# A change to a kernel

A Trainium2 kernel in raw Bass for eight cores. Each change is traced through the code before it is run; then its result is given, and at the end why.

## The inputs

From the reference program:

~~~python
kernel_name = 'mk_prb_d1_jaxref_1024_2764e6'
~~~

The reference program's inputs, by name, type and shape, before any split over the cores:

~~~text
L0_attn_x: float32 [8, 4096, 1024]
L0_attn_W_in: float32 [4192, 1024]
L0_attn_W_dt: float32 [2048, 64]
L0_attn_b_dt: float32 [2048]
L0_attn_A_log: float32 [2048, 16]
L0_attn_D: float32 [2048]
L0_attn_conv_w: float32 [2048, 1, 4]
L0_attn_conv_b: float32 [2048]
L0_attn_W_out: float32 [1024, 2048]
L0_attn_ln_g: float32 [1024]
L0_attn_ln_b: float32 [1024]
L0_ffn_CB: float32 [1024, 1024]
L0_ffn_SCB: float32 [1024]
L0_ffn_bias: float32 [1024]
~~~

## The kernel

This version passes the check below. Parts that the changes do not touch are left out, as marked.

~~~python
import math
import numpy as np
from contextlib import ExitStack
import concourse.bass as bass
import concourse.mybir as mybir
from concourse.bass_utils import run_bass_kernel_spmd
F32 = mybir.dt.float32
F32R = mybir.dt.float32r
BF16 = mybir.dt.bfloat16
AF = mybir.ActivationFunctionType
ALU = mybir.AluOpType
L, D, DI, NS, RK = 4096, 1024, 2048, 16, 64
NJ = DI // 128
NK = D // 128
T = 1024
NW = L // T
NTB = T // 128
NSTEP = NW * NJ
NG = NSTEP * NS
NB = NG // 4
NH = 4
LAG = 3
EPS = 1e-5
def build_nc():
    nc = bass.Bass("TRN2", target_bir_lowering=False)
    def din(name, shape):
        return nc.dram_tensor(name, shape, F32, kind="ExternalInput").ap()
    def dscr(name, shape, dtype):
        return nc.dram_tensor(name, shape, dtype, kind="Internal").ap()
# ... lines 30 to 42 left out
    out = nc.dram_tensor("out", [L, D], F32, kind="ExternalOutput").ap()
    h_WoU = dscr("h_WoU", [12, 128, 4 * 512], BF16)
    h_xnT = dscr("h_xnT", [128, NK, L], BF16)
    h_yg = dscr("h_yg", [128, NJ, L], BF16)
    h_Wx = dscr("h_Wx", [NJ, 128, NK * 128], BF16)
    h_Wz = dscr("h_Wz", [NJ, 128, NK * 128], BF16)
    h_dt = dscr("h_dt", [NW, 128, T], BF16)
    stk = ExitStack()
    ent = stk.enter_context
    with stk:
        def sem(name):
            return ent(nc.semaphore(name))
        def sb(name, shape, dtype):
            return ent(nc.sbuf_tensor(name, shape, dtype))
        pX, pY, pXS, pCV, pDT, pLN, pZ, pOU, pT = [sem(n) for n in (
            "pX", "pY", "pXS", "pCV", "pDT", "pLN", "pZ", "pOU", "pT")]
        aC, aE, aXS, aU, aDT, aZ, aYS, aOA, aOB, aST, aRS, aSM, aS2, aR2, aSQ, aV, aFR = [sem(n) for n in (
            "aC", "aE", "aXS", "aU", "aDT", "aZ", "aYS", "aOA", "aOB", "aST", "aRS", "aSM", "aS2", "aR2", "aSQ", "aV", "aFR")]
        vC, vS, vK, vTI, vXN, vBD, vR, vT2, vO = [sem(n) for n in (
            "vC", "vS", "vK", "vTI", "vXN", "vBD", "vR", "vT2", "vO")]
        gK, gHU, gDT, gDTU, gYG, gBD, gTI, gXN, gR, gT2, gO, gSEQ, gXB, gFF, gLN, gDD, gCD = [sem(n) for n in (
            "gK", "gHU", "gDT", "gDTU", "gYG", "gBD", "gTI", "gXN", "gR", "gT2", "gO", "gSEQ", "gXB", "gFF", "gLN", "gDD", "gCD")]
        qC, qCW, qWS, qXW, qXL, qLN, qWx, qWz = [sem(n) for n in (
            "qC", "qCW", "qWS", "qXW", "qXL", "qLN", "qWx", "qWz")]
        qWxs, qWzs, qWxl, qWzl, qDS, qDL = [sem(n) for n in ("qWxs", "qWzs", "qWxl", "qWzl", "qDS", "qDL")]
        qX1 = [sem("qX1a"), sem("qX1b"), sem("qX1c")]
        qT = [sem("qTa"), sem("qTb")]
        qXS = [sem("qXSa"), sem("qXSb")]
        qH = [sem("qHa"), sem("qHb"), sem("qHc"), sem("qHd")]
        qYS = [sem("qYSa"), sem("qYSb")]
        qDT = [sem("qDTa"), sem("qDTb")]
        qWO = [sem("qWO" + c) for c in "abcdef"]
# ... lines 75 to 83 left out
        identb = sb("identb", [128, 128], BF16)
# ... lines 85 to 88 left out
        Wpre = sb("Wpre", [128, NK, 160], BF16)
# ... lines 90 to 97 left out
        st1 = sb("st1", [128, NW * NTB, 4], F32)
        dtp = sb("dtp", [128, T], BF16)
        dte = sb("dte", [128, 128], BF16)
        CB = [sb("CB_a", [128, NTB, 2 * NS], BF16), sb("CB_b", [128, NTB, 2 * NS], BF16)]
        BD = sb("BD", [128, NS, NTB, 128], BF16)
        CD = sb("CD", [128, NS, NTB, 128], BF16)
        xs = sb("xs", [128, T + 4], F32R)
        hist = sb("hist", [128, NJ, 3], F32R)
        kdiag = sb("kdiag", [128, 4, 128], F32R)
# ... lines 107 to 110 left out
        dtuT = [sb("dtuT_a", [128, NTB, 128], BF16), sb("dtuT_b", [128, NTB, 128], BF16)]
        sz = [sb("sz_a", [128, T], BF16), sb("sz_b", [128, T], BF16)]
        dA = [sb("dA_" + c, [128, T], F32) for c in "abc"]
        hb = sb("hb", [128, NH, T], BF16)
        hT = [sb("hT_" + c, [128, NTB, 128], BF16) for c in "abcd"]
        carry = sb("carry", [128, NJ * NS], F32)
        ysb = sb("ysb", [128, T], F32)
        ygt = sb("ygt", [128, NJ, 128], BF16)
        xnt = sb("xnt", [128, NK, 128], BF16)
        xres = sb("xres", [128, D], F32)
        rr = sb("rr", [128, D], F32)
        ff = sb("ff", [128, D], F32)
        st2 = sb("st2", [128, 8], F32)
        pXt = [ent(nc.psum_tensor("pX_a", [128, T], F32)), ent(nc.psum_tensor("pX_b", [128, T], F32))]
        pYt = ent(nc.psum_tensor("pY_t", [128, T], F32))
        pM = ent(nc.psum_tensor("pM_t", [128, T], F32))
        M0, M1 = pM[:, 0:512], pM[:, 512:1024]
        block = ent(nc.Block())
        def ln1_step(s):
            if 2 <= s < 2 + NTB:
                return NTB + s - 2
            w, jj = divmod(s + 1, NJ)
            return (w + 1) * NTB + jj // 2 if 1 <= w < NW - 1 and jj % 2 == 0 else None
        def lnsmall_step(s):
            return ln1_step(s - 1)
        def o_step(s):
            return s - NJ if NJ <= s < NSTEP else None
        def ln2_step(s):
            q = o_step(s - 1)
            return q // 2 if q is not None and q % 2 == 1 else None
        def first_phase(s):
            if (s + 1) % NJ == 0:
                return ("x", s + 1) if s + 1 < NSTEP else (None, None)
            return "z", s
        def later_phase(s):
            if s % NJ == NJ - 2:
                return "z", s + 1
            return ("x", s + 2) if s + 2 < NSTEP else (None, None)
        NOQ = (NW - 1) * NJ
        NOT = NOQ // 2
        def tok(i):
            return slice(i * 128, (i + 1) * 128)
        def xin_of(i):
            return (ff, xres)[i % 2] if i < NTB else ff
        def xn_of(i):
            return (xn, sz[0])[i % 2] if i < NTB else xn
        def x1_wait(eng, i):
            if i < NTB:
                eng.wait_ge(qX1[i % 2], 16 * (i // 2 + 1))
            else:
                eng.wait_ge(qX1[2], 16 * (i - NTB + 1))
        def T_wait(eng, i):
            if i < NTB:
                eng.wait_ge(qT[i % 2], 16 * (i // 2 + 1))
            else:
                eng.wait_ge(qT[0], 16 * (NTB // 2 + i - NTB + 1))
        def yt_wait(eng, i):
            if i < NOT:
                eng.wait_ge(qYT[0], 16 * (i + 1))
            else:
                k = i - NOT
                eng.wait_ge(qYT[k % 2], 16 * ((NOT if k % 2 == 0 else 0) + k // 2 + 1))
        def x2_wait(eng, i):
            if i < NOT:
                eng.wait_ge(qX2[0], 16 * (i + 1))
            else:
                k = i - NOT
                eng.wait_ge(qX2[k % 2], 16 * ((NOT if k % 2 == 0 else 0) + k // 2 + 1))
        def wo_units(q):
            e = q % 2
            return [6 * e + r for r in range(6)] if q // 2 % 2 == 0 else [11 - 6 * e - r for r in range(6)]
        def o_half(q):
            return wo_units(q)[0] // 6
        def ff_first(q):
            return q // 2 % 2 == 0
# ... lines 186 to 202 left out
        def wo_tail(u):
            if u < 6:
                return wo[wo_slot[u]][:]
            k = u - 6
            return BD[:].rearrange("p a b c -> p (a b c)")[:, k * 2048:(k + 1) * 2048].rearrange("p (k o) -> p k o", o=512)
        @block.sync
        def _(sync):
# ... lines 210 to 217 left out
            for i in range(NTB):
                sync.wait_ge(vXN, i + 1)
                sync.dma_start_transpose(out=xnT[:, :, tok(i)], in_=xn_of(i)[:]).then_inc(qT[i % 2], 16)
                if i + 2 < NTB:
                    sync.dma_start(out=xin_of(i)[:], in_=x[tok(i + 2), :]).then_inc(qX1[i % 2], 16)
                T_wait(sync, i)
                sync.dma_start(out=h_xnT[:, :, tok(i)], in_=xnT[:, :, tok(i)]).then_inc(qXS[0], 16)
            def wo_load(l):
                if l >= len(wo_loads):
                    return
                unit, slot, use = wo_loads[l]
                if use is None:
                    sync.wait_ge(qWS, 16 * 12)
                else:
                    sync.wait_ge(pOU, use + 1)
                src = h_WoU[unit].rearrange("p (k o) -> p k o", o=512)
                sync.dma_start(out=wo[slot][:], in_=src).then_inc(qWO[slot], 16)
            def turn_h(g):
                sync.wait_ge(vS, g + 1)
                if g >= NH:
                    sync.wait_ge(pY, g - NH + 1)
                sync.dma_start_transpose(out=hT[g % NH][:], in_=hb[:, g % NH, :]).then_inc(qH[g % NH], 16)
            def wx_keep(p):
                if p < NJ:
                    sync.wait_ge(qWx, 16 * (p + 1))
                    sync.dma_start(out=h_Wx[p].rearrange("p (k c) -> p k c", c=128), in_=wx[:]).then_inc(qWxs, 16)
            def wz_keep(p):
                if p < NJ:
                    sync.wait_ge(qWz, 16 * (p + 1))
                    sync.dma_start(out=h_Wz[p].rearrange("p (k c) -> p k c", c=128), in_=wz[:]).then_inc(qWzs, 16)
            def wx_load(p):
                if NJ <= p < NSTEP:
                    sync.wait_ge(qWxs, 16 * NJ)
                    sync.wait_ge(pXS, 2 * p)
                    sync.dma_start(out=wx[:], in_=h_Wx[p % NJ].rearrange("p (k c) -> p k c", c=128)).then_inc(qWxl, 16)
            def wz_load(p):
                if NJ <= p < NSTEP:
                    sync.wait_ge(qWzs, 16 * NJ)
                    sync.wait_ge(pZ, 2 * p)
                    sync.dma_start(out=wz[:], in_=h_Wz[p % NJ].rearrange("p (k c) -> p k c", c=128)).then_inc(qWzl, 16)
            for s in range(-1, NSTEP):
                w, j = divmod(s, NJ)
                p = s + 1
                i = ln1_step(s - 1)
# ... lines 262 to 264 left out
                if i is not None:
                    sync.wait_ge(gXN, i - NTB + 1)
                    if i > NTB:
                        sync.wait_ge(pLN, i)
                        sync.wait_ge(qXS[1], 16 * (i - NTB))
                    sync.dma_start_transpose(out=xnTt[:], in_=xn[:]).then_inc(qT[0], 16)
                if s == -1:
                    wx_keep(0)
                for n in range(NS):
                    if s >= 0:
                        turn_h(16 * s + n)
                    if q is not None and q % 2 == 0 and n in (13, 15):
                        wo_load(6 + 3 * q + (n - 13) // 2)
                    if q is not None and q % 2 == 1 and n in (1, 4, 6, 8):
                        wo_load(6 + 3 * (q - 1) + {1: 2, 4: 3, 6: 4, 8: 5}[n])
                    if s == NJ - 1 and n in (5, 7, 9, 11, 13, 15):
                        wo_load((n - 5) // 2)
                    if q is not None and q % 2 == 0 and n == (7 if j == 0 else 1):
                        t = q // 2
                        if t >= 1:
                            sync.wait_ge(pOU, 6 * q)
                        if t % NTB == 0:
                            for k in range(2):
# ... lines 288 to 320 left out
                    if n == 12 and j == NJ - 2 and s >= 0 and w + 1 < NW:
                        sync.wait_ge(pZ, 2 * s + 4)
                        sync.wait_ge(qXS[1], 16 * NTB * (w + 1))
                        sync.dma_start(out=xnT[:], in_=h_xnT[:, :, (w + 1) * T:(w + 2) * T]).then_inc(qXW, 16)
                    if n == 14 and ts is not None:
                        sync.wait_ge(aSM, ts + 1)
                        sync.dma_start(out=h_dt[ts // NTB][:, tok(ts % NTB)], in_=dte[:]).then_inc(qDS, 16)
            sync.wait_ge(pX, NG)
            for u in (8, 9, 10, 11, 6, 7):
                sync.dma_start(out=wo_tail(u), in_=h_WoU[u].rearrange("p (k o) -> p k o", o=512)).then_inc(qWT, 16)
            for k in range(2):
                sync.wait_ge(qYS[k], 16 * (NSTEP // 2))
            sync.wait_ge(pOU, 6 * NOQ)
            sync.dma_start(out=ygt_tail[0], in_=h_yg[:, :, tok(NOT)]).then_inc(qYT[0], 16)
            sync.wait_ge(pY, NG)
            sync.dma_start(out=ygt_tail[1], in_=h_yg[:, :, tok(NOT + 1)]).then_inc(qYT[1], 16)
            for k in range(NTB):
                i = NOT + k
                if k + 2 < NTB:
                    sync.wait_ge(pT, 2 * k + 1)
                    sync.dma_start(out=ygt_tail[k % 2], in_=h_yg[:, :, tok(i + 2)]).then_inc(qYT[k % 2], 16)
                sync.wait_ge(vO, k + 1)
                sync.dma_start(out=out[tok(i), :], in_=out_tail[k % 2][:]).then_inc(qO[k % 2], 16)
# ... lines 344 to 347 left out
        def _(tensor):
            tensor.wait_ge(qCW, 32)
            tensor.wait_ge(vC, 1)
            def ln_small(i):
                src = xnT[:, :, tok(i)] if i < NTB else xnTt[:]
                ps = (M0, M1)[i % 2] if i < NTB else M1
                T_wait(tensor, i)
                for k in range(NK):
                    tensor.matmul(ps[:, 0:128], Wpre[:, k, 0:128], src[:, k, :], start=(k == 0), stop=(k == NK - 1))
                for k in range(NK):
                    ins = tensor.matmul(ps[:, 128:160], src[:, k, :], Wpre[:, k, 128:160], start=(k == 0), stop=(k == NK - 1))
                ins.then_inc(pLN, 1)
            for i in range(NTB):
                if i >= 2:
                    tensor.wait_ge(aSM, i - 1)
                ln_small(i)
            tensor.wait_ge(aSM, NTB)
            def do_X(g):
                s, n = divmod(g, NS)
# ... lines 367 to 379 left out
            def do_y(g):
                s, n = divmod(g, NS)
                w = s // NJ
                if n == 0:
                    if s >= 1:
                        tensor.wait_ge(aYS, s)
                    tensor.wait_ge(gDD, s + 1)
                    for h in range(2):
                        hs = slice(h * 512, (h + 1) * 512)
                        for r in range(2):
                            tensor.matmul(pYt[:, hs], ddiag[:, r, :], ut[:, hs], start=(r == 0), stop=False)
                if s % NJ == 0:
                    tensor.wait_ge(gCD, NS * w + n + 1)
                tensor.wait_ge(qH[g % NH], 16 * (g // NH + 1))
                for tb in range(NTB):
                    ins = tensor.matmul(pYt[:, tok(tb)], hT[g % NH][:, tb, :], CD[:, n, tb, :], start=False, stop=(n == NS - 1 and tb % 4 == 3))
                ins.then_inc(pY, 1)
            def project(kind, p, h, ks):
                wt = wx if kind == "x" else wz
                for k in ks:
                    ins = tensor.matmul((M0, M1)[h], wt[:, k, :], xnT[:, k, h * 512:(h + 1) * 512], start=(k == 0), stop=(k == NK - 1))
                if ks[-1] == NK - 1 and kind == "z":
                    ins.then_inc(pZ, 1)
                if ks[-1] == NK - 1 and kind == "x":
                    ins.then_inc(pXS, 1)
            def weights_wait(kind, p):
                first, later = (qWx, qWxl) if kind == "x" else (qWz, qWzl)
                if p < NJ:
                    tensor.wait_ge(first, 16 * (p + 1))
                else:
                    tensor.wait_ge(later, 16 * (p - NJ + 1))
                if kind == "x" and p >= 1 and p % NJ == 0:
                    tensor.wait_ge(qXW, 16 * (p // NJ))
            def evacuated(kind, p, h):
                if kind == "x":
                    tensor.wait_ge(aXS, 2 * p + h + 1)
                elif kind == "z":
                    tensor.wait_ge(aZ, 2 * p + h + 1)
            def half_tile(q, m0, m1):
                units = wo_units(q)
                for m in range(m0, m1):
                    r, k = divmod(m, 4)
                    unit = units[r]
                    slot, count = wo_use[6 * q + r]
                    split = 8 if ff_first(q) else 16
                    if k == 0:
                        tensor.wait_ge(qWO[slot], 16 * count)
                    c = unit % 6
                    lhs = xnt[:, 4 * c + k, :] if c < 2 else ygt[:, 4 * (c - 2) + k, :]
                    ins = tensor.matmul(M0 if m < split else M1, lhs, wo[slot][:, k, :], start=(m in (0, split)), stop=(m in (split - 1, 23)))
                    if k == 3:
                        ins.then_inc(pOU, 1)
            for s in range(-1, NSTEP):
# ... lines 433 to 440 left out
                for n in range(NS):
# ... lines 442 to 504 left out
                        m0, m1 = {11: (0, 4), 12: (4, 10), 13: (10, 17), 14: (17, 24)}[n] if i is not None else {
                            11: (0, 6), 12: (6, 12), 13: (12, 18), 14: (18, 24)}[n]
                        half_tile(q, m0, m1)
                    if 0 <= 16 * s + n - LAG:
                        do_y(16 * s + n - LAG)
            for g in range(NG - LAG, NG):
                do_y(g)
            tensor.wait_ge(aYS, NSTEP)
            tensor.wait_ge(aOA, NOQ)
            tensor.wait_ge(aOB, NOQ)
            tensor.wait_ge(vS, NG)
            for k in range(NTB):
                i = NOT + k
# ... lines 518 to 536 left out
        def _(scalar):
# ... lines 538 to 540 left out
            def stats(src, dst, k, junk=xn):
                scalar.activation(out=junk[:], in_=src, func=AF.Square, accum_out=dst[:, 1:2]).then_inc(aSQ, 1)
                scalar.wait_ge(aSQ, k + 1)
                return scalar.activation(out=junk[:], in_=src, func=AF.Identity, accum_out=dst[:, 0:1])
            def rstd(dst, src, mid, eps, done, k):
                scalar.activation(out=mid, in_=src, func=AF.Ln, scale=cns[:, 0:1], bias=eps).then_inc(done, 1)
                scalar.wait_ge(done, 2 * k + 1)
                scalar.activation(out=dst, in_=mid, func=AF.Exp, scale=-0.5).then_inc(done, 1)
            def rstd1(i):
                scalar.activation(out=st[:, 4:5], in_=st[:, 3:4], func=AF.Ln, scale=cns[:, 0:1], bias=cns[:, 1:2]).then_inc(aRS, 1)
                scalar.wait_ge(aRS, 2 * i + 1)
                scalar.activation(out=st1[:, i, 2:3], in_=st[:, 4:5], func=AF.Exp, scale=0.5)
                scalar.activation(out=st1[:, i, 3:4], in_=st[:, 4:5], func=AF.Exp, bias=cns[:, 3:4])
                scalar.activation(out=st1[:, i, 0:1], in_=st[:, 4:5], func=AF.Exp, scale=-0.5).then_inc(aRS, 1)
            def ln_small(i):
                wb = (i // NTB) % 2
                ps = (M0, M1)[i % 2] if i < NTB else M1
                scalar.wait_ge(pLN, i + 1)
                if i > NTB:
                    scalar.wait_ge(qDS, 16 * (i - NTB))
                scalar.copy(out=dtp[:, tok(i)] if i < NTB else dte[:], in_=ps[:, 0:128])
                scalar.copy(out=CB[wb][:, i % NTB, :], in_=ps[:, 128:160]).then_inc(aSM, 1)
            def take_x(p, h):
                scalar.wait_ge(pXS, 2 * p + h + 1)
                if p >= 1:
                    scalar.wait_ge(pCV, 2 * p)
                    scalar.wait_ge(gHU, p)
                scalar.copy(out=xs[:, 3 + h * 512:3 + (h + 1) * 512], in_=pM[:, h * 512:(h + 1) * 512]).then_inc(aXS, 1)
            def take_z(p):
                for h in range(2):
                    hs = slice(h * 512, (h + 1) * 512)
                    scalar.wait_ge(pZ, 2 * p + h + 1)
                    if p >= 2:
                        scalar.wait_ge(qYS[p % 2], 16 * (p // 2))
                    scalar.activation(out=sz[p % 2][:, hs], in_=pM[:, hs], func=AF.Silu).then_inc(aZ, 1)
            def take_u(p):
                for h in range(2):
                    hs = slice(h * 512, (h + 1) * 512)
                    scalar.wait_ge(pCV, 2 * p + h + 1)
                    if p >= 1:
                        scalar.wait_ge(pY, 16 * (p - 1) + 1)
                        scalar.wait_ge(gDTU, p)
                    scalar.activation(out=ut[:, hs], in_=pM[:, hs], func=AF.Silu,
                                      bias=convb[:, p % NJ:p % NJ + 1]).then_inc(aU, 1)
# ... lines 585 to 599 left out
            for s in range(-1, NSTEP + 1):
# ... lines 601 to 610 left out
                for n in range(NS):
# ... lines 612 to 619 left out
                    if n in (0, 1) and qp is not None:
# ... lines 621 to 628 left out
                        else:
                            if qp >= 1:
                                scalar.wait_ge(gR, qp)
                            scalar.activation(out=ff[:, 0:512], in_=(M0, M1)[n], func=AF.Identity, scale=st1[:, qp // 2, 2:3],
                                              bias=st1[:, qp // 2, 1:2]).then_inc((aOA, aOB)[n], 1)
                    if n == 4 and s >= 1:
                        scalar.wait_ge(pY, 16 * s)
                        scalar.wait_ge(aDT, min(s + 1, NSTEP))
                        if s >= 2:
                            scalar.wait_ge(gYG, s - 1)
                        scalar.copy(out=ysb[:], in_=pYt[:]).then_inc(aYS, 1)
                    if n == 4 and kind1 == "x":
                        take_x(p1, 0)
# ... lines 642 to 646 left out
                    if n == 8 and more:
                        scalar.wait_ge(pDT, p + 1)
                        if s >= 1:
                            scalar.wait_ge(gYG, s)
                        scalar.activation(out=ysb[:], in_=pM[:], func=AF.Abs, bias=bdt[:, pj:pj + 1]).then_inc(aV, 1)
                        if p >= 1:
                            scalar.wait_ge(qDT[(p - 1) % 2], 16 * ((p - 1) // 2 + 1))
                        scalar.activation(out=dtu[:], in_=pM[:], func=AF.Relu, bias=bdt[:, pj:pj + 1]).then_inc(aFR, 1)
                    if n == 9 and more:
                        scalar.wait_ge(aV, 2 * p + 1)
                        scalar.activation(out=ysb[:], in_=ysb[:], func=AF.Exp, scale=-1.0).then_inc(aV, 1)
                        scalar.wait_ge(aV, 2 * p + 2)
                        scalar.activation(out=dt[p % 2][:], in_=ysb[:], func=AF.Ln, bias=cns[:, 2:3]).then_inc(aDT, 1)
# ... lines 660 to 689 left out
        def _(vector):
# ... lines 691 to 703 left out
            for i in range(NTB):
# ... lines 705 to 714 left out
                vector.tensor_scalar(out=xn_of(i)[:], in0=xin_of(i)[:], scalar1=st[:, 2:3], scalar2=st1[:, i, 0:1],
                                     op0=ALU.add, op1=ALU.mult).then_inc(vXN, 1)
            vector.wait_ge(aSM, NTB)
            for n in range(NS):
                vector.tensor_tensor(out=BD[:, n, :, :], in0=identb[:].unsqueeze(1).to_broadcast([128, NTB, 128]),
                                     in1=CB[0][:, :, NS + n].unsqueeze(2).to_broadcast([128, NTB, 128]), op=ALU.mult).then_inc(vBD, 1)
            def scan(g):
                s, n = divmod(g, NS)
                w, j = divmod(s, NJ)
                vector.wait_ge(pX, g + 1)
                vector.wait_ge(aE, g + 1)
                if g >= NH:
                    vector.wait_ge(qH[g % NH], 16 * (g // NH))
                if n % 4 == 0 and g >= 4:
                    vector.wait_ge(vK, tiny + min(g // 4, NB - 4 * NJ))
                first = 0.0 if w == 0 else carry[:, j * NS + n:j * NS + n + 1]
                vector.tensor_tensor_scan(out=hb[:, g % NH, :], data0=dA[g % 3][:], data1=pXt[g % 2][:],
                                          initial=first, op0=ALU.mult, op1=ALU.add).then_inc(vS, 1)
            def end_batch(b):
                vector.wait_ge(vS, 4 * b + 4)
                vector.tensor_reduce(out=carry[:, 4 * b % (NJ * NS):4 * b % (NJ * NS) + 4], in_=hb[:, :, T - 1:T],
                                     axis=mybir.AxisListType.X, op=ALU.max).then_inc(vK, 1)
            for g in range(NG):
                scan(g)
                if g % 4 == 3 and g < NG - NJ * NS:
                    end_batch(g // 4)
            vector.wait_ge(gLN, 1)
            small = tiny + NB - 4 * NJ
            for k in range(NTB):
# ... lines 744 to 781 left out
        def _(gpsimd):
# ... lines 783 to 785 left out
            def wx_load(p):
                if p >= NJ:
                    return
                if p >= 1:
                    gpsimd.wait_ge(pXS, 2 * p)
                    gpsimd.wait_ge(qWxs, 16 * p)
                gpsimd.dma_start(out=wx[:], in_=Wx[p % NJ].rearrange("p (k c) -> p k c", c=128)).then_inc(qWx, 16)
            def wz_load(p):
                if p >= NJ:
                    return
                if p >= 1:
                    gpsimd.wait_ge(pZ, 2 * p)
                    gpsimd.wait_ge(qWzs, 16 * p)
                gpsimd.dma_start(out=wz[:], in_=Wz[p % NJ].rearrange("p (k c) -> p k c", c=128)).then_inc(qWz, 16)
            def build_BD(w, n):
                gpsimd.wait_ge(pX, 16 * (NJ * w - 1) + n + 1)
                gpsimd.tensor_tensor(out=BD[:, n, :, :], in0=identb[:].unsqueeze(1).to_broadcast([128, NTB, 128]),
                                     in1=CB[w % 2][:, :, NS + n].unsqueeze(2).to_broadcast([128, NTB, 128]),
                                     op=ALU.mult).then_inc(gBD, 1)
            def build_CD(w, n):
                if w >= 1:
                    gpsimd.wait_ge(pY, 16 * (NJ * w - 1) + n + 1)
                gpsimd.tensor_tensor(out=CD[:, n, :, :], in0=identb[:].unsqueeze(1).to_broadcast([128, NTB, 128]),
                                     in1=CB[w % 2][:, :, n].unsqueeze(2).to_broadcast([128, NTB, 128]),
                                     op=ALU.mult).then_inc(gCD, 1)
            def build(w, n0, n1):
                for n in range(n0, n1):
                    if n < NS:
                        build_BD(w, n)
                    if n >= 4:
                        build_CD(w, n - 4)
            def row_stats(t, done):
                gpsimd.tensor_scalar(out=t[:, 2:3], in0=t[:, 0:1], scalar1=-1.0 / D, scalar2=0.0,
                                     op0=ALU.mult, op1=ALU.add).then_inc(gSEQ, 1)
                gpsimd.wait_ge(gSEQ, seq + 1)
                gpsimd.tensor_scalar(out=t[:, 3:4], in0=t[:, 0:1], scalar1=t[:, 2:3], scalar2=t[:, 1:2],
                                     op0=ALU.mult, op1=ALU.add).then_inc(done, 1)
            wx_load(0)
            wz_load(0)
            gpsimd.wait_ge(vC, 2)
            for s in range(-1, NSTEP + 1):
# ... lines 827 to 835 left out
                if more:
# ... lines 837 to 840 left out
                    if p >= 1:
                        gpsimd.wait_ge(gHU, p)
                    gpsimd.tensor_copy(out=xs[:, 0:3], in_=hist[:, pj, 0:3]).then_inc(gK, 1)
                if s == 0:
                    for n in range(NS):
                        build_CD(0, n)
                if qp is not None:
                    i = qp // 2
                    hs = slice(o_half(qp) * 512, (o_half(qp) + 1) * 512)
# ... lines 850 to 877 left out
                    wz_load(s + 1)
                if turn:
                    build(w + 1, 0, 3)
                if j == 0 and 1 <= s < NSTEP:
                    build(w, 14, 20)
                if 1 <= s:
                    gpsimd.wait_ge(aYS, s)
                    gpsimd.wait_ge(aZ, 2 * s)
                    pv = s - 1
                    vw, vj = divmod(pv, NJ)
                    gpsimd.tensor_tensor(out=sz[pv % 2][:], in0=ysb[:], in1=sz[pv % 2][:], op=ALU.mult).then_inc(gYG, 1)
                    gpsimd.wait_ge(gYG, s)
                    gpsimd.dma_start(out=h_yg[:, vj, vw * T:(vw + 1) * T], in_=sz[pv % 2][:]).then_inc(qYS[pv % 2], 16)
                if more:
                    if p >= 1:
                        gpsimd.wait_ge(pY, 16 * (p - 1) + 1)
                    gpsimd.tensor_tensor(out=ddiag[:], in0=identb[:].unsqueeze(1).to_broadcast([128, 2, 128]),
                                         in1=Dhl[:, pj, :].unsqueeze(2).to_broadcast([128, 2, 128]), op=ALU.mult).then_inc(gDD, 1)
                if turn:
                    build(w + 1, 3, 6)
                if t2 is not None:
                    gpsimd.wait_ge(aS2, t2 + 1)
                    row_stats(st2, gT2)
                    seq += 1
                if more:
                    gpsimd.wait_ge(aDT, p + 1)
                    gpsimd.tensor_tensor(out=dt[p % 2][:], in0=dt[p % 2][:], in1=dtu[:], op=ALU.add).then_inc(gDT, 1)
                    gpsimd.wait_ge(gDT, p + 1)
                    gpsimd.tensor_tensor(out=dtu[:], in0=dt[p % 2][:], in1=ut[:], op=ALU.mult).then_inc(gDTU, 1)
                if t1 is not None:
                    gpsimd.wait_ge(aST, t1 + 1)
                    row_stats(st, gTI)
                    seq += 1
# ... lines 911 to 946 left out
                if s == 4:
                    gpsimd.wait_ge(qLN, 16 * 4)
                    gpsimd.tensor_scalar(out=scb[:], in0=scb[:], scalar1=1.0 / 127.0, scalar2=0.0, op0=ALU.mult, op1=ALU.add)
                    gpsimd.tensor_tensor(out=lnb[:], in0=lnb[:], in1=rr[:], op=ALU.add).then_inc(gLN, 1)
                    gpsimd.wait_ge(gLN, 1)
                if turn:
                    build(w + 1, 10, 14)
            for k in range(NTB):
                i = NOT + k
                if k == 0:
                    gpsimd.wait_ge(gO, NOT)
                if k == 1:
                    gpsimd.wait_ge(vS, NG)
                if k >= 2:
                    gpsimd.wait_ge(vO, k - 1)
# ... lines 962 to 971 left out
def _prep(inputs):
    W_in = inputs["L0_attn_W_in"]
    Wo = inputs["L0_attn_W_out"]
    CB = inputs["L0_ffn_CB"]
    def blocks(m):
        return m.reshape(NJ, 128, NK, 128).transpose(0, 3, 2, 1).reshape(NJ, 128, NK * 128)
    B_w, C_w, dt_w = W_in[2 * DI:2 * DI + NS], W_in[2 * DI + NS:2 * DI + 2 * NS], W_in[2 * DI + 2 * NS:]
    pre = np.concatenate([dt_w, dt_w, C_w, B_w], axis=0)
    Wdt = inputs["L0_attn_W_dt"].T
    units = []
    for h in range(2):
        hs = slice(h * 512, (h + 1) * 512)
# ... lines 984 to 1015 left out
~~~

## The check

Each version is built for the chip and then run in the instruction-level simulator with its race detector on. The run must end, and the outputs must be finite and agree with the reference within bounds. A version can fail by a data race, a semaphore race, a deadlock, NaN or inf, wrong values, a read of memory that it has not written, or a refusal by the build. The simulator fills memory that was never written with NaN and refuses most reads of bytes that still belong to an earlier tile.

## Change 1, to the kernel above

~~~diff
--- before.py
+++ after.py
@@ -18,7 +18,8 @@
 NSTEP = NW * NJ
 NG = NSTEP * NS
 NB = NG // 4
-NH = 4
+NT = 12
+NH = 3
 LAG = 3
 EPS = 1e-5
 def build_nc():
@@ -43,6 +44,7 @@
     out = nc.dram_tensor("out", [L, D], F32, kind="ExternalOutput").ap()
     h_WoU = dscr("h_WoU", [12, 128, 4 * 512], BF16)
     h_xnT = dscr("h_xnT", [128, NK, L], BF16)
+    h_C = dscr("h_C", [NW, 4, T], BF16)
     h_yg = dscr("h_yg", [128, NJ, L], BF16)
     h_Wx = dscr("h_Wx", [NJ, 128, NK * 128], BF16)
     h_Wz = dscr("h_Wz", [NJ, 128, NK * 128], BF16)
@@ -54,21 +56,22 @@
             return ent(nc.semaphore(name))
         def sb(name, shape, dtype):
             return ent(nc.sbuf_tensor(name, shape, dtype))
-        pX, pY, pXS, pCV, pDT, pLN, pZ, pOU, pT = [sem(n) for n in (
-            "pX", "pY", "pXS", "pCV", "pDT", "pLN", "pZ", "pOU", "pT")]
+        pX, pY, pYK, pXS, pCV, pDT, pLN, pZ, pOU, pT = [sem(n) for n in (
+            "pX", "pY", "pYK", "pXS", "pCV", "pDT", "pLN", "pZ", "pOU", "pT")]
         aC, aE, aXS, aU, aDT, aZ, aYS, aOA, aOB, aST, aRS, aSM, aS2, aR2, aSQ, aV, aFR = [sem(n) for n in (
             "aC", "aE", "aXS", "aU", "aDT", "aZ", "aYS", "aOA", "aOB", "aST", "aRS", "aSM", "aS2", "aR2", "aSQ", "aV", "aFR")]
         vC, vS, vK, vTI, vXN, vBD, vR, vT2, vO = [sem(n) for n in (
             "vC", "vS", "vK", "vTI", "vXN", "vBD", "vR", "vT2", "vO")]
-        gK, gHU, gDT, gDTU, gYG, gBD, gTI, gXN, gR, gT2, gO, gSEQ, gXB, gFF, gLN, gDD, gCD = [sem(n) for n in (
-            "gK", "gHU", "gDT", "gDTU", "gYG", "gBD", "gTI", "gXN", "gR", "gT2", "gO", "gSEQ", "gXB", "gFF", "gLN", "gDD", "gCD")]
+        gK, gHU, gDT, gDTU, gYG, gBD, gTI, gXN, gR, gT2, gO, gSEQ, gXB, gFF, gLN, gDD, gCD, gH = [sem(n) for n in (
+            "gK", "gHU", "gDT", "gDTU", "gYG", "gBD", "gTI", "gXN", "gR", "gT2", "gO", "gSEQ", "gXB", "gFF", "gLN", "gDD", "gCD", "gH")]
         qC, qCW, qWS, qXW, qXL, qLN, qWx, qWz = [sem(n) for n in (
             "qC", "qCW", "qWS", "qXW", "qXL", "qLN", "qWx", "qWz")]
         qWxs, qWzs, qWxl, qWzl, qDS, qDL = [sem(n) for n in ("qWxs", "qWzs", "qWxl", "qWzl", "qDS", "qDL")]
+        qCS, qCB = sem("qCS"), sem("qCB")
         qX1 = [sem("qX1a"), sem("qX1b"), sem("qX1c")]
         qT = [sem("qTa"), sem("qTb")]
         qXS = [sem("qXSa"), sem("qXSb")]
-        qH = [sem("qHa"), sem("qHb"), sem("qHc"), sem("qHd")]
+        qH = [sem("qHa"), sem("qHb"), sem("qHc")]
         qYS = [sem("qYSa"), sem("qYSb")]
         qDT = [sem("qDTa"), sem("qDTb")]
         qWO = [sem("qWO" + c) for c in "abcdef"]
@@ -98,9 +101,10 @@
         st1 = sb("st1", [128, NW * NTB, 4], F32)
         dtp = sb("dtp", [128, T], BF16)
         dte = sb("dte", [128, 128], BF16)
-        CB = [sb("CB_a", [128, NTB, 2 * NS], BF16), sb("CB_b", [128, NTB, 2 * NS], BF16)]
+        CB = [sb("CB_a", [128, NTB, NT + NS], BF16), sb("CB_b", [128, NTB, NT + NS], BF16)]
         BD = sb("BD", [128, NS, NTB, 128], BF16)
-        CD = sb("CD", [128, NS, NTB, 128], BF16)
+        CD = sb("CD", [128, NT, NTB, 128], BF16)
+        Cbc = sb("Cbc", [128, 4, T], BF16)
         xs = sb("xs", [128, T + 4], F32R)
         hist = sb("hist", [128, NJ, 3], F32R)
         kdiag = sb("kdiag", [128, 4, 128], F32R)
@@ -111,10 +115,11 @@
         dtuT = [sb("dtuT_a", [128, NTB, 128], BF16), sb("dtuT_b", [128, NTB, 128], BF16)]
         sz = [sb("sz_a", [128, T], BF16), sb("sz_b", [128, T], BF16)]
         dA = [sb("dA_" + c, [128, T], F32) for c in "abc"]
-        hb = sb("hb", [128, NH, T], BF16)
-        hT = [sb("hT_" + c, [128, NTB, 128], BF16) for c in "abcd"]
+        hb = sb("hb", [128, 5, T], BF16)
+        hT = [sb("hT_" + c, [128, NTB, 128], BF16) for c in "abc"]
         carry = sb("carry", [128, NJ * NS], F32)
         ysb = sb("ysb", [128, T], F32)
+        Cev = ysb[0:4, 0:64].bitcast(BF16)
         ygt = sb("ygt", [128, NJ, 128], BF16)
         xnt = sb("xnt", [128, NK, 128], BF16)
         xres = sb("xres", [128, D], F32)
@@ -146,10 +151,22 @@
             if s % NJ == NJ - 2:
                 return "z", s + 1
             return ("x", s + 2) if s + 2 < NSTEP else (None, None)
+        def kept(n):
+            return n % 4 == 3
+        def t_count(g):
+            s, n = divmod(g, NS)
+            return NT * s + 3 * (n // 4) + n % 4
+        def hb_of(g):
+            return (0, 4)[g // 4 % 2] if kept(g % NS) else 1 + g % 4
+        def carry_of(g):
+            j, n = g // NS % NJ, g % NS
+            return j * NS + n // 4 * 4 + hb_of(g) - n // 4 % 2
         NOQ = (NW - 1) * NJ
         NOT = NOQ // 2
         def tok(i):
             return slice(i * 128, (i + 1) * 128)
+        def h_C_of(i):
+            return h_C[i // NTB][:, tok(i % NTB)]
         def xin_of(i):
             return (ff, xres)[i % 2] if i < NTB else ff
         def xn_of(i):
@@ -222,6 +239,17 @@
                     sync.dma_start(out=xin_of(i)[:], in_=x[tok(i + 2), :]).then_inc(qX1[i % 2], 16)
                 T_wait(sync, i)
                 sync.dma_start(out=h_xnT[:, :, tok(i)], in_=xnT[:, :, tok(i)]).then_inc(qXS[0], 16)
+                if i >= 1:
+                    sync.wait_ge(aSM, i)
+                    sync.dma_start(out=h_C_of(i - 1), in_=Cev).then_inc(qCS, 16)
+            sync.wait_ge(aSM, NTB)
+            sync.dma_start(out=h_C_of(NTB - 1), in_=Cev).then_inc(qCS, 16)
+            def cbc_load(w, k):
+                sync.wait_ge(qCS, 16 * NTB * (w + 1))
+                if w >= 1:
+                    sync.wait_ge(gH, 4 * (NJ * w - 1) + k + 1)
+                src = h_C[w, k:k + 1, :].to_broadcast([128, T])
+                sync.dma_start(out=Cbc[:, k, :], in_=src).then_inc(qCB, 16)
             def wo_load(l):
                 if l >= len(wo_loads):
                     return
@@ -233,10 +261,11 @@
                 src = h_WoU[unit].rearrange("p (k o) -> p k o", o=512)
                 sync.dma_start(out=wo[slot][:], in_=src).then_inc(qWO[slot], 16)
             def turn_h(g):
+                tc = t_count(g)
                 sync.wait_ge(vS, g + 1)
-                if g >= NH:
-                    sync.wait_ge(pY, g - NH + 1)
-                sync.dma_start_transpose(out=hT[g % NH][:], in_=hb[:, g % NH, :]).then_inc(qH[g % NH], 16)
+                if tc >= NH:
+                    sync.wait_ge(pY, tc - NH + 1)
+                sync.dma_start_transpose(out=hT[tc % NH][:], in_=hb[:, hb_of(g), :]).then_inc(qH[tc % NH], 16)
             def wx_keep(p):
                 if p < NJ:
                     sync.wait_ge(qWx, 16 * (p + 1))
@@ -255,6 +284,8 @@
                     sync.wait_ge(qWzs, 16 * NJ)
                     sync.wait_ge(pZ, 2 * p)
                     sync.dma_start(out=wz[:], in_=h_Wz[p % NJ].rearrange("p (k c) -> p k c", c=128)).then_inc(qWzl, 16)
+            for k in range(4):
+                cbc_load(0, k)
             for s in range(-1, NSTEP):
                 w, j = divmod(s, NJ)
                 p = s + 1
@@ -271,15 +302,19 @@
                 if s == -1:
                     wx_keep(0)
                 for n in range(NS):
-                    if s >= 0:
+                    if s >= 0 and not kept(n):
                         turn_h(16 * s + n)
+                    if s >= 0 and j == NJ - 1 and w + 1 < NW and n in (10, 14):
+                        cbc_load(w + 1, (n - 10) // 4)
+                    if s >= 1 and j == 0 and n in (2, 6):
+                        cbc_load(w, 2 + (n - 2) // 4)
                     if q is not None and q % 2 == 0 and n in (13, 15):
                         wo_load(6 + 3 * q + (n - 13) // 2)
                     if q is not None and q % 2 == 1 and n in (1, 4, 6, 8):
                         wo_load(6 + 3 * (q - 1) + {1: 2, 4: 3, 6: 4, 8: 5}[n])
                     if s == NJ - 1 and n in (5, 7, 9, 11, 13, 15):
                         wo_load((n - 5) // 2)
-                    if q is not None and q % 2 == 0 and n == (7 if j == 0 else 1):
+                    if q is not None and q % 2 == 0 and n == (10 if j == 0 else 1):
                         t = q // 2
                         if t >= 1:
                             sync.wait_ge(pOU, 6 * q)
@@ -322,8 +357,9 @@
                         sync.wait_ge(pZ, 2 * s + 4)
                         sync.wait_ge(qXS[1], 16 * NTB * (w + 1))
                         sync.dma_start(out=xnT[:], in_=h_xnT[:, :, (w + 1) * T:(w + 2) * T]).then_inc(qXW, 16)
-                    if n == 14 and ts is not None:
+                    if n == 13 and ts is not None:
                         sync.wait_ge(aSM, ts + 1)
+                        sync.dma_start(out=h_C_of(ts), in_=Cev).then_inc(qCS, 16)
                         sync.dma_start(out=h_dt[ts // NTB][:, tok(ts % NTB)], in_=dte[:]).then_inc(qDS, 16)
             sync.wait_ge(pX, NG)
             for u in (8, 9, 10, 11, 6, 7):
@@ -332,7 +368,8 @@
                 sync.wait_ge(qYS[k], 16 * (NSTEP // 2))
             sync.wait_ge(pOU, 6 * NOQ)
             sync.dma_start(out=ygt_tail[0], in_=h_yg[:, :, tok(NOT)]).then_inc(qYT[0], 16)
-            sync.wait_ge(pY, NG)
+            sync.wait_ge(pY, NT * NSTEP)
+            sync.wait_ge(pYK, 4 * NSTEP)
             sync.dma_start(out=ygt_tail[1], in_=h_yg[:, :, tok(NOT + 1)]).then_inc(qYT[1], 16)
             for k in range(NTB):
                 i = NOT + k
@@ -355,7 +392,9 @@
                 for k in range(NK):
                     tensor.matmul(ps[:, 0:128], Wpre[:, k, 0:128], src[:, k, :], start=(k == 0), stop=(k == NK - 1))
                 for k in range(NK):
-                    ins = tensor.matmul(ps[:, 128:160], src[:, k, :], Wpre[:, k, 128:160], start=(k == 0), stop=(k == NK - 1))
+                    tensor.matmul(ps[:, 128:156], src[:, k, :], Wpre[:, k, 128:156], start=(k == 0), stop=(k == NK - 1))
+                for k in range(NK):
+                    ins = tensor.matmul(ps[0:4, 160:288], Wpre[:, k, 156:160], src[:, k, :], start=(k == 0), stop=(k == NK - 1))
                 ins.then_inc(pLN, 1)
             for i in range(NTB):
                 if i >= 2:
@@ -388,12 +427,19 @@
                         hs = slice(h * 512, (h + 1) * 512)
                         for r in range(2):
                             tensor.matmul(pYt[:, hs], ddiag[:, r, :], ut[:, hs], start=(r == 0), stop=False)
+                tc = t_count(g)
                 if s % NJ == 0:
-                    tensor.wait_ge(gCD, NS * w + n + 1)
-                tensor.wait_ge(qH[g % NH], 16 * (g // NH + 1))
+                    tensor.wait_ge(gCD, NT * w + tc - NT * s + 1)
+                tensor.wait_ge(qH[tc % NH], 16 * (tc // NH + 1))
                 for tb in range(NTB):
-                    ins = tensor.matmul(pYt[:, tok(tb)], hT[g % NH][:, tb, :], CD[:, n, tb, :], start=False, stop=(n == NS - 1 and tb % 4 == 3))
+                    ins = tensor.matmul(pYt[:, tok(tb)], hT[tc % NH][:, tb, :], CD[:, tc % NT, tb, :], start=False, stop=False)
                 ins.then_inc(pY, 1)
+            def do_y_kept(b):
+                tensor.wait_ge(gH, b + 1)
+                for h in range(2):
+                    hs = slice(h * 512, (h + 1) * 512)
+                    ins = tensor.matmul(pYt[:, hs], identb[:], hb[:, hb_of(4 * b + 3), hs], start=False, stop=(b % 4 == 3))
+                ins.then_inc(pYK, 1)
             def project(kind, p, h, ks):
                 wt = wx if kind == "x" else wz
                 for k in ks:
@@ -505,10 +551,16 @@
                         m0, m1 = {11: (0, 4), 12: (4, 10), 13: (10, 17), 14: (17, 24)}[n] if i is not None else {
                             11: (0, 6), 12: (6, 12), 13: (12, 18), 14: (18, 24)}[n]
                         half_tile(q, m0, m1)
-                    if 0 <= 16 * s + n - LAG:
+                    if 0 <= 16 * s + n - LAG and not kept((n - LAG) % NS):
                         do_y(16 * s + n - LAG)
-            for g in range(NG - LAG, NG):
-                do_y(g)
+                    if s >= 0 and n in (8, 13):
+                        do_y_kept(4 * s + (n - 8) // 5)
+                    if s >= 1 and n in (1, 2):
+                        do_y_kept(4 * s - 3 + n)
+            do_y(NG - 3)
+            do_y(NG - 2)
+            do_y_kept(NB - 2)
+            do_y_kept(NB - 1)
             tensor.wait_ge(aYS, NSTEP)
             tensor.wait_ge(aOA, NOQ)
             tensor.wait_ge(aOB, NOQ)
@@ -559,7 +611,10 @@
                 if i > NTB:
                     scalar.wait_ge(qDS, 16 * (i - NTB))
                 scalar.copy(out=dtp[:, tok(i)] if i < NTB else dte[:], in_=ps[:, 0:128])
-                scalar.copy(out=CB[wb][:, i % NTB, :], in_=ps[:, 128:160]).then_inc(aSM, 1)
+                if i >= 1:
+                    scalar.wait_ge(qCS, 16 * i)
+                scalar.copy(out=Cev, in_=ps[0:4, 160:288])
+                scalar.copy(out=CB[wb][:, i % NTB, :], in_=ps[:, 128:156]).then_inc(aSM, 1)
             def take_x(p, h):
                 scalar.wait_ge(pXS, 2 * p + h + 1)
                 if p >= 1:
@@ -578,7 +633,7 @@
                     hs = slice(h * 512, (h + 1) * 512)
                     scalar.wait_ge(pCV, 2 * p + h + 1)
                     if p >= 1:
-                        scalar.wait_ge(pY, 16 * (p - 1) + 1)
+                        scalar.wait_ge(pY, NT * (p - 1) + 1)
                         scalar.wait_ge(gDTU, p)
                     scalar.activation(out=ut[:, hs], in_=pM[:, hs], func=AF.Silu,
                                       bias=convb[:, p % NJ:p % NJ + 1]).then_inc(aU, 1)
@@ -632,7 +687,10 @@
                             scalar.activation(out=ff[:, 0:512], in_=(M0, M1)[n], func=AF.Identity, scale=st1[:, qp // 2, 2:3],
                                               bias=st1[:, qp // 2, 1:2]).then_inc((aOA, aOB)[n], 1)
                     if n == 4 and s >= 1:
-                        scalar.wait_ge(pY, 16 * s)
+                        scalar.wait_ge(pY, NT * s)
+                        scalar.wait_ge(pYK, 4 * s)
+                        if lnsmall_step(s - 1) is not None:
+                            scalar.wait_ge(qCS, 16 * (lnsmall_step(s - 1) + 1))
                         scalar.wait_ge(aDT, min(s + 1, NSTEP))
                         if s >= 2:
                             scalar.wait_ge(gYG, s - 1)
@@ -648,6 +706,8 @@
                         scalar.wait_ge(pDT, p + 1)
                         if s >= 1:
                             scalar.wait_ge(gYG, s)
+                        if p == 0:
+                            scalar.wait_ge(qCS, 16 * NTB)
                         scalar.activation(out=ysb[:], in_=pM[:], func=AF.Abs, bias=bdt[:, pj:pj + 1]).then_inc(aV, 1)
                         if p >= 1:
                             scalar.wait_ge(qDT[(p - 1) % 2], 16 * ((p - 1) // 2 + 1))
@@ -717,22 +777,26 @@
             vector.wait_ge(aSM, NTB)
             for n in range(NS):
                 vector.tensor_tensor(out=BD[:, n, :, :], in0=identb[:].unsqueeze(1).to_broadcast([128, NTB, 128]),
-                                     in1=CB[0][:, :, NS + n].unsqueeze(2).to_broadcast([128, NTB, 128]), op=ALU.mult).then_inc(vBD, 1)
+                                     in1=CB[0][:, :, NT + n].unsqueeze(2).to_broadcast([128, NTB, 128]), op=ALU.mult).then_inc(vBD, 1)
             def scan(g):
                 s, n = divmod(g, NS)
                 w, j = divmod(s, NJ)
                 vector.wait_ge(pX, g + 1)
                 vector.wait_ge(aE, g + 1)
-                if g >= NH:
-                    vector.wait_ge(qH[g % NH], 16 * (g // NH))
+                tc = t_count(g)
+                if kept(n) and g >= 8:
+                    vector.wait_ge(pYK, g // 4 - 1)
+                if not kept(n) and tc >= NH:
+                    vector.wait_ge(qH[tc % NH], 16 * (tc // NH))
                 if n % 4 == 0 and g >= 4:
                     vector.wait_ge(vK, tiny + min(g // 4, NB - 4 * NJ))
-                first = 0.0 if w == 0 else carry[:, j * NS + n:j * NS + n + 1]
-                vector.tensor_tensor_scan(out=hb[:, g % NH, :], data0=dA[g % 3][:], data1=pXt[g % 2][:],
+                first = 0.0 if w == 0 else carry[:, carry_of(g):carry_of(g) + 1]
+                vector.tensor_tensor_scan(out=hb[:, hb_of(g), :], data0=dA[g % 3][:], data1=pXt[g % 2][:],
                                           initial=first, op0=ALU.mult, op1=ALU.add).then_inc(vS, 1)
             def end_batch(b):
                 vector.wait_ge(vS, 4 * b + 4)
-                vector.tensor_reduce(out=carry[:, 4 * b % (NJ * NS):4 * b % (NJ * NS) + 4], in_=hb[:, :, T - 1:T],
+                c0 = 4 * b % (NJ * NS)
+                vector.tensor_reduce(out=carry[:, c0:c0 + 4], in_=hb[:, b % 2:b % 2 + 4, T - 1:T],
                                      axis=mybir.AxisListType.X, op=ALU.max).then_inc(vK, 1)
             for g in range(NG):
                 scan(g)
@@ -800,20 +864,29 @@
             def build_BD(w, n):
                 gpsimd.wait_ge(pX, 16 * (NJ * w - 1) + n + 1)
                 gpsimd.tensor_tensor(out=BD[:, n, :, :], in0=identb[:].unsqueeze(1).to_broadcast([128, NTB, 128]),
-                                     in1=CB[w % 2][:, :, NS + n].unsqueeze(2).to_broadcast([128, NTB, 128]),
+                                     in1=CB[w % 2][:, :, NT + n].unsqueeze(2).to_broadcast([128, NTB, 128]),
                                      op=ALU.mult).then_inc(gBD, 1)
             def build_CD(w, n):
                 if w >= 1:
-                    gpsimd.wait_ge(pY, 16 * (NJ * w - 1) + n + 1)
-                gpsimd.tensor_tensor(out=CD[:, n, :, :], in0=identb[:].unsqueeze(1).to_broadcast([128, NTB, 128]),
-                                     in1=CB[w % 2][:, :, n].unsqueeze(2).to_broadcast([128, NTB, 128]),
+                    gpsimd.wait_ge(pY, NT * (NJ * w - 1) + t_count(n) + 1)
+                gpsimd.tensor_tensor(out=CD[:, t_count(n), :, :], in0=identb[:].unsqueeze(1).to_broadcast([128, NTB, 128]),
+                                     in1=CB[w % 2][:, :, t_count(n)].unsqueeze(2).to_broadcast([128, NTB, 128]),
                                      op=ALU.mult).then_inc(gCD, 1)
             def build(w, n0, n1):
                 for n in range(n0, n1):
                     if n < NS:
                         build_BD(w, n)
-                    if n >= 4:
+                    if n >= 4 and not kept(n - 4):
                         build_CD(w, n - 4)
+            def times_C(b):
+                s, k = divmod(b, 4)
+                gpsimd.wait_ge(vS, 4 * b + 4)
+                if s < NSTEP - NJ:
+                    gpsimd.wait_ge(vK, NTB + b + 1)
+                if s % NJ == 0:
+                    gpsimd.wait_ge(qCB, 16 * (4 * (s // NJ) + k + 1))
+                h = hb[:, hb_of(4 * b + 3), :]
+                gpsimd.tensor_tensor(out=h, in0=h, in1=Cbc[:, k, :], op=ALU.mult).then_inc(gH, 1)
             def row_stats(t, done):
                 gpsimd.tensor_scalar(out=t[:, 2:3], in0=t[:, 0:1], scalar1=-1.0 / D, scalar2=0.0,
                                      op0=ALU.mult, op1=ALU.add).then_inc(gSEQ, 1)
@@ -841,9 +914,12 @@
                     if p >= 1:
                         gpsimd.wait_ge(gHU, p)
                     gpsimd.tensor_copy(out=xs[:, 0:3], in_=hist[:, pj, 0:3]).then_inc(gK, 1)
+                if s >= 1:
+                    times_C(4 * s - 1)
                 if s == 0:
                     for n in range(NS):
-                        build_CD(0, n)
+                        if not kept(n):
+                            build_CD(0, n)
                 if qp is not None:
                     i = qp // 2
                     hs = slice(o_half(qp) * 512, (o_half(qp) + 1) * 512)
@@ -878,8 +954,6 @@
                     wz_load(s + 1)
                 if turn:
                     build(w + 1, 0, 3)
-                if j == 0 and 1 <= s < NSTEP:
-                    build(w, 14, 20)
                 if 1 <= s:
                     gpsimd.wait_ge(aYS, s)
                     gpsimd.wait_ge(aZ, 2 * s)
@@ -890,20 +964,26 @@
                     gpsimd.dma_start(out=h_yg[:, vj, vw * T:(vw + 1) * T], in_=sz[pv % 2][:]).then_inc(qYS[pv % 2], 16)
                 if more:
                     if p >= 1:
-                        gpsimd.wait_ge(pY, 16 * (p - 1) + 1)
+                        gpsimd.wait_ge(pY, NT * (p - 1) + 1)
                     gpsimd.tensor_tensor(out=ddiag[:], in0=identb[:].unsqueeze(1).to_broadcast([128, 2, 128]),
                                          in1=Dhl[:, pj, :].unsqueeze(2).to_broadcast([128, 2, 128]), op=ALU.mult).then_inc(gDD, 1)
+                if 0 <= s < NSTEP:
+                    times_C(4 * s)
+                if j == 0 and 1 <= s < NSTEP:
+                    build(w, 14, 20)
                 if turn:
                     build(w + 1, 3, 6)
-                if t2 is not None:
-                    gpsimd.wait_ge(aS2, t2 + 1)
-                    row_stats(st2, gT2)
-                    seq += 1
                 if more:
                     gpsimd.wait_ge(aDT, p + 1)
                     gpsimd.tensor_tensor(out=dt[p % 2][:], in0=dt[p % 2][:], in1=dtu[:], op=ALU.add).then_inc(gDT, 1)
                     gpsimd.wait_ge(gDT, p + 1)
                     gpsimd.tensor_tensor(out=dtu[:], in0=dt[p % 2][:], in1=ut[:], op=ALU.mult).then_inc(gDTU, 1)
+                if 0 <= s < NSTEP:
+                    times_C(4 * s + 1)
+                if t2 is not None:
+                    gpsimd.wait_ge(aS2, t2 + 1)
+                    row_stats(st2, gT2)
+                    seq += 1
                 if t1 is not None:
                     gpsimd.wait_ge(aST, t1 + 1)
                     row_stats(st, gTI)
@@ -951,6 +1031,8 @@
                     gpsimd.wait_ge(gLN, 1)
                 if turn:
                     build(w + 1, 10, 14)
+                if 0 <= s < NSTEP:
+                    times_C(4 * s + 2)
             for k in range(NTB):
                 i = NOT + k
                 if k == 0:
@@ -976,7 +1058,8 @@
     def blocks(m):
         return m.reshape(NJ, 128, NK, 128).transpose(0, 3, 2, 1).reshape(NJ, 128, NK * 128)
     B_w, C_w, dt_w = W_in[2 * DI:2 * DI + NS], W_in[2 * DI + NS:2 * DI + 2 * NS], W_in[2 * DI + 2 * NS:]
-    pre = np.concatenate([dt_w, dt_w, C_w, B_w], axis=0)
+    turned = [n for n in range(NS) if n % 4 != 3]
+    pre = np.concatenate([dt_w, dt_w, C_w[turned], B_w, C_w[3::4]], axis=0)
     Wdt = inputs["L0_attn_W_dt"].T
     units = []
     for h in range(2):
~~~

### Trace

1. The diff in order.
 - `NT = 12`, `NH = 3`: twelve states per step are turned by DMA; `kept(n)` (n = 3, 7, 11, 15) marks the other four.
 - New DRAM `h_C`; semaphores `pYK`, `gH`, `qCS`, `qCB` added, `qHd` dropped.
 - `CB` goes to 28 columns, `CD` to 12 slots; new `Cbc` [128,4,T]; `hb` 5 slots, `hT` 3; `Cev` is a bf16 view of `ysb[0:4, 0:64]`.
 - Helpers `t_count`, `hb_of`, `carry_of`, `h_C_of`.
 - Sync: `Cev` stores on `qCS`, `cbc_load` on `qCB`, `turn_h` by `t_count`, a ygt load moved to n = 10, ts store to n = 13, new tail waits.
 - Tensor: `ln_small` gains a [4,128] product; `do_y` skips kept states; `do_y_kept` counts `pYK`.
 - Scalar: `Cev` copy, new `qCS`, `pYK`, `pY` waits.
 - Vector: scan waits, carry index, reduce slots.
 - Pool: `times_C`, builds renumbered and moved, `t2` block moved.
 - `_prep`: reordered C rows.

2. Sizes. NJ = 16, NK = 8, NTB = 8, NSTEP = 64, NG = 1024, NB = 256. Per partition: `CB` −128 bytes for the pair, `CD` −8192, `Cbc` +8192, `hb` +2048, `hT` −2048. The net is −128, so space is no concern. Three more semaphores net; the total cannot be formed from the print.

3. Column order. `pre` is dt 128, turned C 12, B 16, kept C 4: columns 128..139, 140..155, 156..159. `CB` receives 128:156, C at `t_count(n)` and B at `NT + n`, matching every build. The new product has M = 4, N = 128 and writes `ps[0:4, 160:288]` inside one 512-column half. Its start flag clears bits of finished groups only, and the Trainium skill says bits go, not data. Operands are legal.

4. Do the `hb` slots and carries agree? Turned states use 1 + n%4, slots 1..3; kept use slot 0 for even batches, 4 for odd. The reduce for b = 0 reads slots 0..3, column 0 kept, 1..3 turned. `carry_of` for n = 3 gives 0; n = 0 gives 1. For b = 1 it reads 1..4: n = 4 gives 4+1−1 = 4, n = 7 gives 4+4−1 = 7. They agree.

5. Reuse of `hb`. A turned scan waits `qH[tc % NH] >= 16 * (tc // NH)`; tc%3 equals n%4 as 12s is divisible by 3, so this is the slot's earlier transpose. A kept scan of batch b waits `pYK >= b - 1`, so batch b−2 has been consumed. `times_C` waits `vS >= 4b+4` and `vK >= NTB + b + 1` before overwriting; whether the vector preamble adds exactly NTB to `vK` stands in omitted lines (`tiny`). The reduce never touches the other parity's kept slot.

6. Accumulation into `pYt`. At step s, n = 1, PE issues `do_y(16s-2)` and `do_y_kept(4s-2)`; n = 2 issues `do_y_kept(4s-1)` with stop; n = 3 issues `do_y(16s)` with start after `aYS >= s`. ACT's copy waits `pY >= 12s` and `pYK >= 4s`, which are all contributions. Identity times `hb` gives h·C in channel-by-token layout, as the diagonal form does. The tail issues NG−3, NG−2, then batches 254 and 255: 768 and 256 counts, as the sync waits ask.

7. Does Pool deadlock against PE? `do_y_kept(4s)` at n = 8 needs `times_C(4s)`, which follows `gDD`; that wants `pY >= 12s+1`, met at n = 3. `do_y_kept(4s+1)` at n = 13 needs `aDT >= s+2`, produced at ACT n = 9. `times_C(4s+2)` is needed only in the next step. The first `cbc_load` of window 1 sits at s = 15, n = 10 and wants `gH >= 61`, batch 60, computed mid step. Loads 2 and 3 at s = 16 want 63 and 64, from the end of Pool step 15 and the start of 16. No cycle is visible in the printed lines.

8. `Cev` shares `ysb`. ACT writes it after waiting `qCS >= 16*i`; sync stores it after `aSM`, one store at a time. At n = 4 ACT waits `qCS` for the previous step's store; at p = 0, n = 8, it waits 16·8. `qCS` therefore has a single store outstanding per wait. The ACT placement of the later `ln_small` calls is omitted, though the waits fit one after n = 9.

9. `qCB`. Sync runs `for k in range(4): cbc_load(0, k)`. Each call does `sync.wait_ge(qCS, 16 * NTB * (w + 1))`, that is 128 for w = 0, already satisfied on the second call, and no `gH` wait applies for w = 0. So four DMAs are issued back to back, each `.then_inc(qCB, 16)`, total 64. Is there a reader of an intermediate value? Pool's `times_C(0)` waits `qCB >= 16 * (4*0 + 0 + 1)` = 16, `times_C(1)` 32, `times_C(2)` 48, `times_C(3)` 64.

10. Does anything else order the four loads against the first wait? Sync does not wait on `qCB` between calls, and before `times_C(0)` the printed Pool waits concern `vS`, `vK`, `aDT`-type counts, none from these loads. The DMA page of the Trainium skill states that completion is not FIFO per issuing engine, and that with two DMAs sharing a semaphore a lower wait can pass on a mixture of increments. Thus 16 may come from parts of loads 0 to 3 while `Cbc[:, 0, :]` is incomplete. Distance in time is not an order.

11. Later windows. For w = 1, load 1 at n = 14 waits `gH >= 62`, not `qCB` or load 0. `times_C(64)` waits 80 while load 1, carrying the sum to 96, may be outstanding. The same ambiguity recurs. Elsewhere the printed kernel alternates semaphores for overlapping transfers (`qX1`, `qYT`, `qO`) or waits for a full total (`qWS, 16 * 12`), so `qCB` stands apart.

12. Weighing. Indices, accumulation, slot reuse and queue order hold where printed. The fault met first is the intermediate wait on `qCB` with four unordered DMA increments, first at `times_C(0)`. It is present on every schedule as an unordered wait, and also exposes `Cbc` to a stale read. The forecast is a semaphore race; the leftover doubt is whether the detector treats same-queue loads as ordered.

Verdict before the run: it fails with a semaphore race (chance of passing: 30 in 100).

### Result

The version passed the check. It also gave the right result on a Trainium2 chip.

## Why change 1 passed

A near version failed with a data race:

~~~text
RaceCondition: Single-core race (core 0)
WRITE(ysb) without proper synchronization with prior op READ(ysb) that updates qCS to 128, but this WRITE only waited on qCS >= 112. The prior op is SDMA packets on HWDGE queue of SP (qSPDynamicHW) engines 0,1,2,3 (#37 on engine 0).
Prior Instruction I-107 :  SP DMACopy out=[dt.bfloat16@h_C_set+896:[[1024, 4], [1, 128]]] in=[dt.bfloat16@ysb_set:[[2048, 4], [1, 128]]] queue=qSPDynamicHW mode=Copy oob_is_err=True cce_op=AluOpType.bypass single_packet=False ant_dge_precooked=True  update:S[qCS]+=16
[cut]
~~~

From that version to this one:

~~~diff
--- before.py
+++ after.py
@@ -707,4 +707,6 @@
                         if s >= 1:
                             scalar.wait_ge(gYG, s)
+                        if p == 0:
+                            scalar.wait_ge(qCS, 16 * NTB)
                         scalar.activation(out=ysb[:], in_=pM[:], func=AF.Abs, bias=bdt[:, pj:pj + 1]).then_inc(aV, 1)
                         if p >= 1:
~~~

The place most easily broken is `Cev = ysb[0:4, 0:64].bitcast(BF16)`: the C rows are stored to `h_C` from the buffer that ACT later fills with its `Abs` result. In the prologue, `ln_small(7)` waits `qCS >= 16 * 7` = 112 before refilling `Cev`, which covers stores 0 to 6. The eighth store, `h_C_of(NTB - 1)`, raises `qCS` to 128. At p = 0 nothing else printed makes ACT wait for it; the line `scalar.wait_ge(qCS, 16 * NTB)` does.

The near version lacks that line. Its message names the store into `h_C_set+896` (7 × 128), reaching 128, against a write of `ysb` that had waited only for 112. The writer is not named; it is likely the `Abs` activation just after the added line. Later steps are guarded by the `lnsmall_step(s - 1)` wait before the `ysb` copy.

The rule comes from the message: a compute engine's write must be ordered after the reads of the DMA still reading those bytes, as a wait for its full count orders it.

The shared `qCB` is covered separately. Pool waits `pY >= 1` before `times_C(0)`, and `do_y(0)` waits `qH[0] >= 16`, a transpose issued on SP behind all four loads. The DMA page says a semaphore increment lands after every earlier write of its SDMA engine. With all 16 engines in the transpose (likely; its split is not printed), the loads have landed.

The trace in hindsight. Step 10 went wrong: "the printed Pool waits concern `vS`, `vK`, `aDT`-type counts, none from these loads". In the `if more:` block just before `times_C(4 * s)` stands `gpsimd.wait_ge(pY, NT * (p - 1) + 1)`, which step 7 had itself used. At s = 0 it asks `pY >= 1`; following that to `qH[0]`, and on to SP issue order, shows the loads ordered, provided the transpose runs on all 16 engines.

Step 11 fails likewise. `times_C(64)` follows `pY >= 193`, so it follows the transpose of g = 256, issued after loads 0 and 1. For load 2, `times_C(66)` follows the scan of g = 266, which waits for the transpose of g = 262, issued after load 2 at n = 2; for load 3, `times_C(67)` follows the scan of g = 270, which waits for that of g = 266, issued after load 3 at n = 6.

Step 9's count of 64 is right, but an early `qCB` value does not make the read stale once the data has landed. Step 8 did close the `ysb` risk with the right line. Step 12 therefore ranked a fault that the passing version does not show.

To carry over. When several DMAs share a semaphore and a reader waits for an intermediate count, follow the reader's other waits back to any later DMA on the same queue, and check which engines that DMA uses, before calling the loads unordered. When a new view aliases an old buffer, check that the buffer's first later write is ordered after the last store's reads, for instance by a wait for its full count.
